# A change to a kernel

A Trainium2 kernel in raw Bass. Each change is traced through the code before it is run; then its result is given, and at the end why.

## The inputs

From the reference program:

~~~python
kernel_name = 'mk_gps_d1_gnn_r32_877eb1'
~~~

The reference program's inputs, by name, type and shape:

~~~text
x: float32 [625, 768]
src: int32 [10625]
dst: int32 [10625]
L0_gnn_W1s: float32 [768, 768]
L0_gnn_b1s: float32 [768]
L0_gnn_W1d: float32 [768, 768]
L0_gnn_b1d: float32 [768]
L0_gnn_attn1: float32 [8, 96]
L0_gnn_ln1_w: float32 [768]
L0_gnn_ln1_b: float32 [768]
L0_gnn_Wos: float32 [768, 768]
L0_gnn_bos: float32 [768]
L0_gnn_Wod: float32 [768, 768]
L0_gnn_bod: float32 [768]
L0_gnn_attno: float32 [1, 768]
L0_gnn_lno_w: float32 [768]
L0_gnn_lno_b: float32 [768]
L0_mix_qkv_w: float32 [2304, 768]
L0_mix_qkv_b: float32 [2304]
L0_mix_proj_w: float32 [768, 768]
L0_mix_proj_b: float32 [768]
L0_mix_proj_mat: float32 [256, 64]
L0_ffn_gate_weight: float32 [8, 768]
L0_ffn_gate_bias: float32 [8]
L0_ffn_w1: float32 [8, 512, 768]
L0_ffn_w2: float32 [8, 768, 512]
L0_ffn_w3: float32 [8, 512, 768]
L0_ffn_sw1: float32 [512, 768]
L0_ffn_sw2: float32 [768, 512]
L0_ffn_sw3: float32 [512, 768]
~~~

## The kernel

This version passes the check below. Parts that the changes do not touch are left out, as marked.

~~~python
from contextlib import ExitStack
import concourse.bass as bass
from concourse import mybir
ACT = mybir.ActivationFunctionType
ALU = mybir.AluOpType
AX = mybir.AxisListType
F32 = mybir.dt.float32
F32R = mybir.dt.float32r
F16 = mybir.dt.float16
I32 = mybir.dt.int32
N = 625
P = 125
T = N // P
D = 768
KC = D // 128
HALF = D // 2
# ... lines 17 to 28 left out
DX = D + HEADS1
MH = 12
MD = 64
# ... lines 32 to 38 stand in the diff
NB = (JOBS + 1) * BL
INTER = 512
IC = INTER // 128
# ... lines 42 to 44 left out
PIECE = 1536
def build(nc, x, src, dst, W1s, b1s, W1d, b1d, attn1, ln1_w, ln1_b, Wos, bos, Wod, bod, attno, lno_w,
          lno_b, qkv_wT, qk_bcols, v_brow, proj_wT, proj_b, proj_matT, gate_wT, gate_bias, moe_w, out):
    ctx = ExitStack()
    with ctx:
        def sem(name):
            return ctx.enter_context(nc.semaphore(name))
        def sb(name, shape, dt, stack=ctx):
            return stack.enter_context(nc.sbuf_tensor(name, shape, dt))
        def zone(tensors):
            with ExitStack() as here:
                return [sb(name, shape, dt, here) for name, shape, dt in tensors]
        def dram(name, shape, dt=F32):
            return nc.dram_tensor(name, shape, dt, kind="Internal").ap()
        WL = [DX, D + 1]
# ... lines 60 to 63 left out
        xf_rows = dram("xf_rows", (N, D))
        y_rows = dram("y_rows", (2 * N + 128, D))
        ident = sb("ident", [128, 128], F32)
        iota_i = sb("iota_i", [128, TP], I32)
# ... lines 68 to 87 left out
        qk_bias = sb("qk_bias", [128, 2 * KC], F32)
# ... lines 89 to 95 left out
        gate_w_raw = sb("gate_w_raw", [128, KC, 8], F32)
        gate_w_hi = sb("gate_w_hi", [128, KC, 8], F32R)
        gate_w_lo = sb("gate_w_lo", [128, KC, 8], F32R)
        ones_row = sb("ones_row", [1, P], F32)
        token_i = sb("token_i", [P, T, 2, 2], I32)
        token_f = sb("token_f", [P, T, 2, 2], F32)
        empty_i = sb("empty_i", [128, 1], I32)
# ... lines 103 to 109 left out
        numbers = sb("numbers", [P, 128], F32)
        job_count = sb("job_count", [P, 8], F32)
        job_end = sb("job_end", [P, 9], F32)
# ... lines 113 to 119 stand in the diff
        lower = sb("lower", [P, P], F32)
        ones = sb("ones", [P, P], F32)
        lst = sb("lst", [128, NB, 4], I32)
        gather_i = sb("gather_i", [128, BL], I32)
# ... lines 124 to 133 stand in the diff
        xt = sb("xt", [128, T * D], F32)
        xt_v = xt[:, 0:KC * N].rearrange("p (k n) -> p k n", k=KC)
        x2 = xt[0:P, :].rearrange("p (t d) -> p t d", t=T)
        (at,) = zone([("at", [128, 2, KC, TP], F32R)])
        mix_qt, mix_kt, mix_v, mix_kp, mix_kv = zone([
            ("mix_qt", [128, 2, N], F32), ("mix_kt", [128, 2, N], F32), ("mix_v", [P, 2, T, 2, MD + 1], F32),
# ... lines 140 to 147 stand in the diff
            ("wraw0", [128, KC, HALF], F32), ("wraw1", [128, KC, HALF], F32), ("fd_stage", [P, T, DX], F32)])
        ring_s, ring_d, hot_s, hot_d = zone([
            ("ring_s", [EP, G, DX], F32), ("ring_d", [EP, G, DX], F32),
            ("hot_s", [EP, G, TP], F16), ("hot_d", [EP, G, TP], F16)])
        _, mix_w, pmt, v_row, mix_out, mix_qp = zone([
            ("under_ring", [P, 2 * G * DX], F32), ("mix_w", [128, 2, KC, 3 * 128], F32),
            ("pmt", [128, MF], F32), ("v_row", [1, D], F32), ("mix_out", [P, T, MH, MD + 1], F32),
            ("mix_qp", [128, 2, 2, N], F32)])
        _, wraw9, wp8, wp9 = zone([
            ("under_ring2", [P, 2 * G * DX], F32), ("wraw9", [128, KC, HALF], F32),
            ("wp8", [128, 2, KC, HALF], F32R), ("wp9", [128, 2, KC, HALF], F32R)])
        wp, wraw = [wp0, wp1] * 4 + [wp8, wp9], [wraw0, wraw1] * 4 + [wraw8, wraw9]
        _, neg, elu_o_t, elu_m_t = zone([
            ("under_neg", [P, 6 * KC * HALF + T * DX], F32), ("neg", [128, NEG_W], F32),
            ("elu_o", [P, D], F32), ("elu_m", [P, D], F32)])
        dl2, dpt2, elu_o2, elu_m2 = zone([
            ("dl2", [P, T, N], F32), ("dpt2", [P, 4 * N], F32), ("elu_o2", [P, D], F32), ("elu_m2", [P, D], F32)])
        _, gnn, _, xf = zone([
            ("under_gnn", [P, 2 * G * DX], F32), ("gnn", [P, T, D], F32),
            ("under_xf", [P, 6 * 6 * INTER - 2 * G * DX - 2 * T * D], F32), ("xf", [P, T, D], F32)])
        (we,) = zone([("we", [128, 6, 6 * INTER], F32R)])
        _, eraw, silu = zone([("under_we", [128, 6 * 6 * INTER], F32), ("eraw", [128, 3, PIECE], F32),
                              ("silu", [128, 2, TP], F32)])
        (y_in,) = zone([("y_in", [P, T, 2, D], F32)])
        raws = [eraw[:, 0, :], eraw[:, 1, :], eraw[:, 2, :], raw3[:, :], raw4[:, :], raw5[:, :]]
        sb("zone_c", [128, 6 * 6 * INTER + 3 * PIECE + 2 * TP - T * D], F32)
        b1 = sb("b1", [P, T, D], F32)
        ps = ctx.enter_context(nc.psum_tensor("ps", [128, 8, 512], F32))
# ... lines 176 to 188 left out
        pool_turn = sem("pool_turn")
# ... lines 190 to 218 left out
        eraw_loaded = [sem(f"eraw_loaded{i}") for i in range(6)]
        dispatch_const, xf_stored = sem("dispatch_const"), sem("xf_stored")
        routed_ready, place_full, place_read = sem("routed_ready"), sem("place_full"), sem("place_read")
# ... lines 222 to 232 stand in the diff
        out_stored = sem("out_stored")
        step = sem("step")
        astep = sem("astep")
        def pt_psum(u):
            return ps[0:P, 2 * (u % 2):2 * (u % 2) + 2, :].rearrange("p a b -> p (a b)")[:, 512 - 4 * P:512 + P]
        def tr_psum(n, t):
            if n == 0:
                b = 2 * ((t + 2) % 4)
            elif n == 1:
                b = 6
            else:
                b = (0 if n == 3 else 4) + 2 * (t % 2)
            return (ps[:, b:b + 2, :].rearrange("p a b -> p (a b)")[:, 512 - 4 * P:512 + 2 * P]
# ... lines 246 to 267 stand in the diff
            return n * T + t + 1 if n < 2 else 2 * T + 2 * t + (n - 2) + 1
        block = ctx.enter_context(nc.Block())
        TABLE = 16 * len(PARTS) * T
# ... lines 271 to 281 left out
        def row(v):
            return v.rearrange("(a d) -> a d", a=1).to_broadcast([128, D])
        @block.sync
        def _(sp):
# ... lines 286 to 290 left out
            def load_half(q):
# ... lines 292 to 294 left out
                sp.dma_start(wraw[q][:, :, :], w.rearrange("(k p) n -> p k n", p=128)
                             [:, :, h * HALF:(h + 1) * HALF]).then_inc(raw_loaded[q % 2], 16)
# ... lines 297 to 369 left out
            sp.wait_ge(mix_full, mix_count("v", KC - 1, 0))
# ... lines 371 to 376 left out
            def load_piece(e, q, slot):
                sp.dma_start(raws[slot], moe_w[bass.ds(e, 1) if not isinstance(e, int) else slice(e, e + 1), q, :, :]
                             .rearrange("a p n -> (a p) n")).then_inc(eraw_loaded[slot], 16)
            def store_xf():
                for t in range(T):
                    sp.wait_ge(ln_done, 2 * T + t + 1)
                    for a, b in PARTS:
                        sp.dma_start(xf_rows[t * P + a:t * P + b, :], xf[a:b, t, :]).then_inc(xf_stored, 16)
            sp.wait_ge(xagain_used, 1)
            for q in range(6):
                if q == 3:
                    sp.wait_ge(agg_full[1], T)
# ... lines 389 to 417 stand in the diff
                                 .rearrange("(p j) d -> p j d", j=2)[a:b, :, :]).then_inc(y_loaded[t], 16)
            for t in range(T):
# ... lines 420 to 423 left out
        @block.gpsimd
        def _(pool):
            pool.memset(ident[:, :], 0.0).then_inc(const_ready, 1)
            pool.wait_ge(const_ready, 1)
            pool.affine_select(out=ident[:, :], in_=ident[:, :], compare_op=ALU.not_equal, fill=1.0, base=0,
# ... lines 429 to 442 left out
            def edges(l):
                def gather_src(t):
                    j = t % G
                    pool.indirect_dma_start(
                        out=ring_s[:, j, 0:WL[l]], out_offset=None, in_=table_src[l],
                        in_offset=bass.IndirectOffsetOnAxis(ap=src_i[:, t:t + 1], axis=0)).then_inc(gathered[j], 16)
                def gather_dst(t):
                    j = t % G
                    pool.indirect_dma_start(
                        out=ring_d[:, j, 0:WL[l]], out_offset=None, in_=table_dst[l],
                        in_offset=bass.IndirectOffsetOnAxis(ap=dst_i[:, t:t + 1], axis=0)).then_inc(gathered[j], 16)
                def scatter(t):
                    pool.indirect_dma_start(
                        out=dense_logits[l], out_offset=bass.IndirectOffsetOnAxis(ap=cell_i[:, t:t + 1], axis=0),
                        in_=logits[:, t, 0:HL[l]], in_offset=None).then_inc(scattered[t % W], 16)
# ... lines 458 to 472 left out
                        pool.wait_ge(scattered[t % W], scatters(l, t - W))
                    scatter(t)
# ... lines 475 to 508 stand in the diff
            def after(ins):
                ticks[0] += 1
# ... lines 511 to 515 left out
            def transposed_hi(n, t):
                cols = slice(t * P, (t + 1) * P)
                act.wait_ge(tr_full, n * T + t + 1)
                if n == 0:
                    act.copy(xt_v[:, :, cols], tr_psum(n, t))
                act.copy(at[:, 0, :, cols], tr_psum(n, t)).then_inc(tr_hi, 1)
            def weights_hi(qs):
                for q in qs:
# ... lines 524 to 526 left out
                    act.copy(wp[q][:, 0, :, :], wraw[q][:, :, :]).then_inc(w_hi, 1)
# ... lines 528 to 555 left out
            def dense(l):
# ... lines 557 to 576 left out
                for u in range(H * T + OUT_LAG[l] + (2 if l == 0 else 0)):
# ... lines 578 to 580 left out
                    if 0 <= v < H * T:
# ... lines 582 to 585 left out
                        act.copy(pt[:, m * N:(m + 1) * N], pt_psum(v)).then_inc(pt_copied[l], 1)
# ... lines 587 to 612 left out
            for n, (kind, r, h, i) in enumerate(MIX_STEPS):
# ... lines 614 to 618 left out
                if kind in ("q", "k"):
                    which, dstt = (0, mix_qt) if kind == "q" else (1, mix_kt)
                    c0, c1 = MIX_COLS[i]
                    last = act.activation(dstt[:, m, c0:c1], ps[:, b, 0:c1 - c0], ACT.Identity,
                                          bias=qk_bias[:, which * KC + r:which * KC + r + 1])
                elif kind == "v":
                    t0, t1 = (0, 4) if i == 0 else (4, T)
                    last = act.copy(mix_v[:, m, t0:t1, :, 0:MD],
                                    ps[0:P, b, 0:(t1 - t0) * 128].rearrange("p (t h d) -> p t h d", h=2, d=MD))
                elif kind == "kp":
                    t0, t1 = 2 * i, min(2 * i + 2, T)
                    last = features(mix_kp[:, h, t0:t1, :], ps[0:P, b, 0:(t1 - t0) * MF].rearrange("p (t m) -> p t m", m=MF))
                elif kind == "qp":
                    c0, c1 = MIX_COLS[i % 2]
                    last = features(mix_qp[:, h, i // 2, c0:c1], ps[:, b, 0:c1 - c0])
                elif kind == "kv":
                    last = act.copy(mix_kv[:, h, :, :], ps[:, b, 0:2 * (MD + 1)].rearrange("p (m d) -> p m d", m=2))
                else:
                    last = act.copy(mix_out[:, :, 2 * r + h, :], ps[0:P, b, 0:T * (MD + 1)].rearrange("p (t d) -> p t d", t=T))
# ... lines 638 to 643 left out
            act.copy(gate_w_hi[:, :, :], gate_w_raw[:, :, :]).then_inc(gw_hi, 1)
            def split_hi(g, qs):
                for q in qs:
                    if g is None:
                        act.wait_ge(eraw_loaded[q % 4], 16 * (q // 4 + 1))
                    else:
# ... lines 650 to 656 stand in the diff
            transposed_hi(3, 4)
            split_hi(None, (2, 3))
# ... lines 659 to 662 left out
            split_hi(None, (4, 5))
            for j in range(IC):
                a = 4 * (j % 2)
                act.wait_ge(up_full, j + 1)
                if j >= 2:
                    act.wait_ge(hid_lo, j - 1)
                act.activation(silu[:, j % 2, 0:314], ps[:, a, 0:314], ACT.Silu)
# ... lines 670 to 698 stand in the diff
            def after(ins):
                ticks[0] += 1
                ins.then_inc(step, 1)
                dve.wait_ge(step, ticks[0])
            def ln_stats(t, src):
                for h in range(2):
                    last = dve.bn_stats(stats[:, t, h, :], src[:, h * HALF:(h + 1) * HALF])
# ... lines 706 to 710 left out
            def normalise(t, src, dst):
                return dve.tensor_scalar(dst, src, mv[:, t, 0:1], rstd[:, t:t + 1], ALU.subtract, ALU.mult)
            def normalise_rows(t, v):
                after(dve.scalar_tensor_tensor(out=v, in0=v, scalar=mv[:, t, 0:1], in1=rows[0:P, 0, :],
                                               op0=ALU.subtract, op1=ALU.mult))
                return dve.scalar_tensor_tensor(out=v, in0=v, scalar=rstd[:, t:t + 1], in1=rows[0:P, 1, :],
                                                op0=ALU.mult, op1=ALU.add)
            def transposed_lo(n, t):
                cols = slice(t * P, (t + 1) * P)
                dve.wait_ge(tr_hi, n * T + t + 1)
                dve.tensor_tensor(at[:, 1, :, cols], tr_psum(n, t), at[:, 0, :, cols].bitcast(F32), ALU.subtract).then_inc(tr_lo, 1)
            def weights_lo(qs):
                for q in qs:
                    dve.wait_ge(w_hi, q + 1)
                    dve.tensor_tensor(wp[q][:, 1, :, :], wraw[q][:, :, :], wp[q][:, 0, :, :].bitcast(F32),
                                      ALU.subtract).then_inc(w_lo, 1)
            def products_out(q, dest, bias_row, name, attention=False, tiles=range(T)):
                h = q % 2
                dve.wait_ge(rows_loaded[name], 48 if name == "gat1" else 16)
                for t in tiles:
                    u = 5 * q + t
                    dve.wait_ge(mm_full, u + 1)
                    dve.tensor_tensor(dest[:, t, h * HALF:(h + 1) * HALF], ps[0:P, u % 4, 0:HALF],
                                      rows[0:P, bias_row, h * HALF:(h + 1) * HALF], ALU.add).then_inc(mm_used, 1)
# ... lines 735 to 773 left out
            dve.scalar_tensor_tensor(out=cell_i[:, :], in0=dst_f[:, :], scalar=float(N), in1=src_f[:, :],
                                     op0=ALU.mult, op1=ALU.add).then_inc(idx_ready, 1)
# ... lines 776 to 784 left out
            def scale_attention(l):
                dve.wait_ge(ext_ready, (2 * l + 2) * T)
                dve.tensor_scalar(rows[:, 2, :], rows[:, 2, :], 0.8, None, ALU.mult).then_inc(att_scaled, 1)
            def edge_sum(l, t):
                j = t % G
                dve.wait_ge(gathered[j], gathers(l, t))
                dve.tensor_tensor(ring_s[:, j, 0:WL[l]], ring_s[:, j, 0:WL[l]], ring_d[:, j, 0:WL[l]], ALU.add).then_inc(z_ready[l], 1)
            def edges_first():
# ... lines 793 to 796 left out
                def weigh(t):
                    dve.wait_ge(z_ready[0], t + 1)
                    v = ring_s[:, t % G, 0:D]
                    dve.scalar_tensor_tensor(out=v, in0=v, scalar=0.0, in1=rows[:, 2, :], op0=ALU.max, op1=ALU.mult).then_inc(mul_ready[0], 1)
                def heads(t):
                    dve.wait_ge(mul_ready[0], t + 1)
                    dve.tensor_reduce(head_sum[:, t % 2, :], ring_s[:, t % G, 0:D].rearrange("p (h d) -> p h d", h=HEADS1),
                                      AX.X, ALU.add).then_inc(sum_ready, 1)
                def total(t):
                    dve.wait_ge(sum_ready, t + 1)
                    dve.tensor_tensor(logits[:, t, :], head_sum[:, t % 2, :], ring_s[:, t % G, D:DX], ALU.add).then_inc(edge_done[0], 1)
# ... lines 808 to 819 left out
            def edges_second():
                def weigh(t):
                    dve.wait_ge(z_ready[1], t + 1)
                    j = t % G
                    dve.scalar_tensor_tensor(out=ring_d[:, j, 0:D], in0=ring_s[:, j, 0:D], scalar=0.0, in1=rows[:, 2, :],
                                             op0=ALU.max, op1=ALU.mult, accum_out=head_sum[:, t % 2, 0:1]).then_inc(mul_ready[1], 1)
                def total(t):
                    dve.wait_ge(mul_ready[1], t + 1)
                    dve.tensor_tensor(logits[:, t, 0:1], head_sum[:, t % 2, 0:1], ring_s[:, t % G, D:D + 1], ALU.add).then_inc(edge_done[1], 1)
# ... lines 829 to 836 left out
            def project():
                def divide():
# ... lines 839 to 841 left out
                    for t in range(T):
                        dve.tensor_tensor(b1[:, t, :].rearrange("p (h d) -> p h d", d=MD), mix_out[:, t, :, 0:MD],
                                          mix_rden[:, t, :].unsqueeze(2).to_broadcast([P, MH, MD]), ALU.mult).then_inc(mixo_done, 1)
# ... lines 845 to 852 left out
            def dense(l, dest):
# ... lines 854 to 861 left out
                def negate(c, h0=0, h1=H):
                    dve.tensor_scalar(mxv[:, c, h0:h1], mxv[:, c, h0:h1], -1.0, None, ALU.mult).then_inc(max_ready[l], 1)
# ... lines 864 to 946 left out
            def finish(c):
                o = gnn[:, c, :]
                ln_stats(c, o)
                ln_rstd(2, c)
                after(normalise_rows(c, o))
                after(dve.tensor_tensor(x2[:, c, :], x2[:, c, :], o, ALU.add))
                if c >= 2:
                    transposed_lo(3, c - 2)
                ln_stats(c, x2[:, c, :])
                ln_rstd(3, c)
                normalise(c, x2[:, c, :], xf[:, c, :]).then_inc(ln_done, 1)
# ... lines 958 to 973 left out
            dve.wait_ge(gw_hi, 1)
            dve.tensor_tensor(gate_w_lo[:, :, :], gate_w_raw[:, :, :], gate_w_hi[:, :, :].bitcast(F32), ALU.subtract).then_inc(gw_lo, 1)
# ... lines 976 to 987 stand in the diff
            split_lo(None, (2, 3))
            def cmp(o, a, b, op):
                after(dve.tensor_tensor(o, a, b, op))
            dve.wait_ge(gate_exp, 1)
            after(dve.tensor_scalar(gate_s[:, :, :], gate_s[:, :, :], 1.0, None, ALU.add))
            after(dve.reciprocal(gate_s[:, :, :], gate_s[:, :, :]))
            after(dve.tensor_tensor(gate_k[:, :, :], gate_s[:, :, :], gate_b[:, :].unsqueeze(1).to_broadcast([P, T, 8]), ALU.add))
            pairs = gate_k[:, :, :].rearrange("p t (g e) -> p t g e", e=2)
            after(dve.tensor_tensor(gate_g[:, :, :], pairs[:, :, :, 0], pairs[:, :, :, 1], ALU.add))
            def ranks(score, n):
                after(dve.memset(gate_r[:, :, 0:n], 0.0))
                for i in range(n):
# ... lines 1000 to 1005 left out
                    after(dve.tensor_tensor(gate_r[:, :, 0:n], gate_r[:, :, 0:n], gate_t[:, :, 0:n], ALU.add))
            ranks(gate_g, 4)
            after(dve.tensor_scalar(gate_t[:, :, 0:4], gate_r[:, :, 0:4], 2.0, -BIG, ALU.is_ge, ALU.mult))
            gt2 = gate_t[:, :, 0:4].unsqueeze(3).to_broadcast([P, T, 4, 2])
            after(dve.tensor_tensor(pairs, pairs, gt2, ALU.add))
            ranks(gate_k, 8)
            after(dve.tensor_scalar(gate_t[:, :, :], gate_r[:, :, :], 2.0, None, ALU.is_lt))
            after(dve.tensor_tensor(gate_s[:, :, :], gate_s[:, :, :], gate_t[:, :, :], ALU.mult))
            after(dve.tensor_reduce(gate_g[:, :, 0:1].rearrange("p t a -> p (t a)"), gate_s[:, :, :], AX.X, ALU.add))
            after(dve.tensor_scalar(gate_g[:, :, 0:1], gate_g[:, :, 0:1], 1e-6, None, ALU.add))
            after(dve.reciprocal(gate_g[:, :, 0:1], gate_g[:, :, 0:1]))
            after(dve.tensor_tensor(cw[:, :, 0:8], gate_s[:, :, :], gate_g[:, :, 0:1].to_broadcast([P, T, 8]), ALU.mult))
            dve.tensor_scalar(routed[:, :, :], gate_r[:, :, :], 2.0, None, ALU.is_lt).then_inc(routed_ready, 1)
            def entry(j, values, o):
                after(dve.tensor_scalar(step_f[:, :, :], gate_r[:, :, :], float(j), None, ALU.is_equal))
                after(dve.tensor_tensor(step_f[:, :, :], step_f[:, :, :], values, ALU.mult))
                after(dve.tensor_reduce(o, step_f[:, :, :], AX.X, ALU.add))
# ... lines 1023 to 1025 left out
            def places():
# ... lines 1027 to 1030 left out
                for t in range(T):
                    after(dve.tensor_tensor(before[:, t + 1, :], before[:, t, :], step_f[:, t, :], ALU.add))
                after(dve.tensor_scalar(job_count[:, :], before[:, T, :], 0.0, None, ALU.is_gt))
                for m in range(CAP, N, CAP):
                    after(dve.scalar_tensor_tensor(out=job_count[:, :], in0=before[:, T, :], scalar=float(m),
                                                   in1=job_count[:, :], op0=ALU.is_gt, op1=ALU.add))
                after(dve.memset(job_end[:, 0:1], 0.0))
                for e in range(ROUTED):
                    after(dve.tensor_tensor(job_end[:, e + 1:e + 2], job_end[:, e:e + 1], job_count[:, e:e + 1], ALU.add))
                after(dve.tensor_tensor(job_cmp[:, :, :], numbers[:, 0:JOBS + 1].unsqueeze(2).to_broadcast([P, JOBS + 1, 8]),
# ... lines 1041 to 1047 stand in the diff
                for m in range(256, N, 128):
                    after(dve.scalar_tensor_tensor(out=blocks_f[:, :, :], in0=place[:, :, :], scalar=float(m),
                                                   in1=blocks_f[:, :, :], op0=ALU.is_ge, op1=ALU.add))
                dve.scalar_tensor_tensor(out=place[:, :, :], in0=blocks_f[:, :, :], scalar=-128.0, in1=place[:, :, :],
                                         op0=ALU.mult, op1=ALU.add)
                after(dve.tensor_tensor(list_block[:, :, :], list_block[:, :, :], blocks_f[:, :, :], ALU.add))
# ... lines 1054 to 1060 left out
                for c in range(3):
                    v = (of_choice(2, NB) if c == 2 else
                         token_f[:, :, :, c].rearrange("p t j -> p (t j)").unsqueeze(2).to_broadcast([P, 2 * T, NB]))
                    last = dve.tensor_tensor(entries[:, :, :, c], block_hot[:, :, :], v, ALU.mult)
                last.then_inc(entries_ready, 1)
            def read_list():
                dve.wait_ge(list_full, 1)
                v = ps[:, 3, 400:400 + 3 * NB].rearrange("p (b c) -> p b c", c=3)
                dve.tensor_copy(lst[:, :, 0], v[:, :, 0])
                dve.tensor_copy(lst[:, :, 2].bitcast(F32), v[:, :, 2])
                after(dve.tensor_scalar(empty_row[:, :], v[:, :, 1], 0.0, empty_f[:, 0:1], ALU.is_equal, ALU.mult))
                dve.scalar_tensor_tensor(out=lst[:, :, 1], in0=v[:, :, 1], scalar=-1.0, in1=empty_row[:, :],
                                         op0=ALU.add, op1=ALU.add).then_inc(list_ready, 1)
            dve.wait_ge(xf_stored, 16 * len(PARTS) * T)
            split_lo(None, (4, 5))
            for j in range(IC):
                a = 4 * (j % 2) + 2
                dve.wait_ge(silu_done, j + 1)
                dve.tensor_tensor(silu[:, j % 2, 0:314], silu[:, j % 2, 0:314], ps[:, a, 0:314], ALU.mult)
                dve.tensor_tensor(silu[:, j % 2, 314:TP], silu[:, j % 2, 314:TP], ps[:, a + 1, 0:312], ALU.mult).then_inc(hid_f, 1)
                dve.wait_ge(hid_hi, j + 1)
                dve.tensor_tensor(hid[:, 1, j, :], silu[:, j % 2, :], hid[:, 0, j, :].bitcast(F32),
                                  ALU.subtract).then_inc(hid_lo, 1)
# ... lines 1084 to 1087 left out
            for u in range(10):
                if u in (0, 4):
                    split_lo(0, (0, 1) if u == 0 else (2, 3))
                t, h = u // 2, u % 2
# ... lines 1092 to 1125 stand in the diff
                    dve.tensor_tensor(x2[:, t, :], x2[:, t, :], y_in[:, t, j, :], ALU.add).then_inc(sum_done, 1)
                    if j == 0:
                        dve.wait_ge(sum_done, 2 * t + 1)
        @block.tensor
        def _(pe):
            def mm3(o, lt, r, start, stop):
                pe.matmul(o, lt(0), r(0), start=start, stop=False)
                pe.matmul(o, lt(0), r(1), start=False, stop=False)
                return pe.matmul(o, lt(1), r(0), start=False, stop=stop)
            def transposes(n, t, src):
# ... lines 1136 to 1142 left out
                elif n == 1:
                    pe.wait_ge(elu_min[0], 4)
                elif n == 3:
                    pe.wait_ge(pt_copied[1], T)
                for k in range(KC):
                    last = pe.transpose(tr_psum(n, t)[:, k, :], src[:, t, k * 128:(k + 1) * 128], ident[0:P, 0:P])
# ... lines 1149 to 1176 left out
            def count(j, start):
# ... lines 1178 to 1284 left out
            def gate_product(t):
                pe.wait_ge(tr_lo, 3 * T + t + 1)
                for k in range(KC):
                    last = mm3(ps[0:P, 7, t * 8:(t + 1) * 8], lambda s: at[:, s, k, t * P:(t + 1) * P],
                               lambda s: (gate_w_hi, gate_w_lo)[s][:, k, :], k == 0, k == KC - 1)
# ... lines 1290 to 1294 left out
                gate_product(t)
            transposes(3, 4, xf)
            gate_product(3)
# ... lines 1298 to 1304 stand in the diff
                if j >= 2:
                    pe.wait_ge(hid_f, j - 1)
                for m in range(2):
                    for n, (a, b_) in enumerate(((0, 314), (314, TP))):
# ... lines 1309 to 1311 left out
                        for k in range(KC):
                            last = mm3(ps[:, bank, 0:b_ - a], lambda s: w13[m][s][:, k, j * 128:(j + 1) * 128],
                                       lambda s: at[:, s, k, a:b_], k == 0, k == KC - 1)
                last.then_inc(up_full, 1)
                if j == 1:
                    pe.wait_ge(hid_f, 1)
                    pe.wait_ge(dispatch_const, 2)
                    pe.wait_ge(routed_ready, 1)
# ... lines 1320 to 1326 stand in the diff
                last = pe.matmul(ps[:, 3, 400:400 + 3 * NB], slot_hot[:, n, :], entries[:, n, :, :].rearrange("p b c -> p (b c)"),
                                 start=n == 0, stop=n == 2 * T - 1)
            last.then_inc(list_full, 1)
            for us in (range(4), range(4, 8), range(8, 10)):
                for k in range(IC):
                    if us[0] == 0:
                        pe.wait_ge(hid_lo, k + 1)
                    for u in us:
# ... lines 1335 to 1337 left out
                        if u >= 8 and k == 0:
                            pe.wait_ge(down_used, down_bank(u) + 1)
                        last = mm3(ps[0:P, down_bank(u), 0:HALF], lambda s: hid[:, s, k, t * P:(t + 1) * P],
                                   lambda s: w2v[s][:, k, h * HALF:(h + 1) * HALF], k == 0, k == IC - 1)
# ... lines 1342 to 1383 stand in the diff
    def features(r, h):
        return [("kp", r, h, i) for i in range(3)] + [("qp", r, h, i) for i in range(4)]
    steps = feed("q", 0) + feed("k", 0) + feed("v", 0)
    for r in range(KC):
# ... lines 1388 to 1401 left out
_ORDER = ['x', 'src', 'dst', 'W1s', 'b1s', 'W1d', 'b1d', 'attn1', 'ln1_w', 'ln1_b', 'Wos', 'bos', 'Wod', 'bod',
          'attno', 'lno_w', 'lno_b', 'qkv_wT', 'qk_bcols', 'v_brow', 'proj_wT', 'proj_b', 'proj_matT', 'gate_wT',
          'gate_bias', 'moe_w']
def lay_out(inputs):
# ... lines 1406 to 1410 left out
    g['x'], g['src'], g['dst'] = a['x'], a['src'], a['dst']
# ... lines 1412 to 1443 left out
~~~

## The check

Each version is built for the chip and then run in the instruction-level simulator with its race detector on. The run must end, and the outputs must be finite and agree with the reference within bounds. A version can fail by a data race, a semaphore race, a deadlock, NaN or inf, wrong values, a read of memory that it has not written, or a refusal by the build. The simulator fills memory that was never written with NaN and refuses most reads of bytes that still belong to an earlier tile.

## Change 1, to the kernel above

~~~diff
--- before.py
+++ after.py
@@ -32,7 +32,7 @@
 MF = 256
 EXPERTS = 9
 ROUTED = EXPERTS - 1
-CAP = 256
+CAP = 128
 BL = CAP // 128
 JOBS_MIN = -(-2 * N // CAP) // 2 * 2
 JOBS = -(-((2 * N + ROUTED * (CAP - 1)) // CAP) // 2) * 2
@@ -113,7 +113,7 @@
         job_cmp = sb("job_cmp", [P, JOBS + 1, 8], F32)
         job_expert_f = sb("job_expert_f", [P, JOBS + 1], F32)
         job_expert = sb("job_expert", [P, JOBS + 1], I32)
-        jobs_i = sb("jobs_i", [P, 1], I32)
+        jobs_i = sb("jobs_i", [P, 2], I32)
         blocks_f = sb("blocks_f", [P, T, 8], F32)
         list_block = sb("list_block", [P, T, 8], F32)
         before = sb("before", [P, T + 1, 8], F32)
@@ -124,10 +124,10 @@
         scatter_i = sb("scatter_i", [128, BL], I32)
         counts, rows = zone([("counts", [P, T, N], F32), ("rows", [128, 4, D], F32)])
         (hid,) = zone([("hid", [128, 2, IC, TP], F32R)])
-        hid_s, raw4, raw5, y_1 = zone([("hid_s", [128, 2, IC, CAP], F32R), ("raw4", [128, PIECE], F32),
-                                       ("raw5", [128, PIECE], F32), ("y_1", [128, D], F32)])
+        hid_t, hid_rows, raw4, raw5, y_sb = zone([("hid_t", [128, 2, IC, CAP], F32R), ("hid_rows", [128, INTER], F32),
+                                                   ("raw4", [128, PIECE], F32), ("raw5", [128, PIECE], F32), ("y_sb", [128, D], F32)])
         sb("zone_d", [128, T * N + 4 * D], F32)
-        raw3, xg = zone([("raw3", [128, PIECE], F32), ("xg", [128, BL, D], F32)])
+        raw3, xg = zone([("raw3", [128, PIECE], F32), ("xg", [128, D], F32)])
         _, slot_hot, entries = zone([("under_hot", [128, PIECE], F32), ("slot_hot", [P, 2 * T, 128], F32), ("entries", [P, 2 * T, NB, 3], F32)])
         fs = sb("fs", [P, T, DX], F32)
         (wraw8,) = zone([("wraw8", [128, KC, HALF], F32)])
@@ -140,8 +140,7 @@
             ("mix_kp", [P, 2, T, MF], F32), ("mix_kv", [128, 2, 2, MD + 1], F32)])
         dl1 = zone([("dl_a", [P, N * 8], F32), ("dl_b", [P, N * 8], F32), ("de_a", [P, 8, N], F32),
                     ("de_b", [P, 8, N], F32), ("under_raw", [P, 2 * KC * TP - 5000 + 1], F32), ("dpt", [P, 4 * N], F32)])
-        atg0, atg1, y_0 = zone([("atg0", [128, 2, KC, CAP], F32R), ("atg1", [128, 2, KC, CAP], F32R), ("y_0", [128, D], F32)])
-        atg, y_sb = [atg0, atg1], [y_0, y_1]
+        (atg,) = zone([("atg", [128, 2, KC, CAP], F32R)])
         sb("zone_a", [128, 2 * KC * TP], F32)
         wp0, wp1, wraw0, wraw1, fd_stage = zone([
             ("wp0", [128, 2, KC, HALF], F32R), ("wp1", [128, 2, KC, HALF], F32R),
@@ -222,11 +221,11 @@
         jobs_ready, entries_ready, list_full, list_ready = (sem(n) for n in ("jobs_ready", "entries_ready", "list_full", "list_ready"))
         landed = sem("landed")
         gather_i_ready, scatter_i_ready = sem("gather_i_ready"), sem("scatter_i_ready")
-        xg_loaded = [sem(f"xg_loaded{i}") for i in range(BL)]
+        xg_loaded, ht_full = sem("xg_loaded"), sem("ht_full")
         tg_full, tg_hi, tg_lo, w1_used = sem("tg_full"), sem("tg_hi"), sem("tg_lo"), sem("w1_used")
         y_loaded = [sem(f"y_loaded{t}") for t in range(T)]
         sum_done = sem("sum_done")
-        e_hi, e_lo = sem("e_hi"), sem("e_lo")
+        up_hi, up_lo, w2_hi, w2_lo = (sem(n) for n in ("up_hi", "up_lo", "w2_hi", "w2_lo"))
         up_full, silu_done, hid_f, hid_hi, hid_lo = (sem(n) for n in
             ("up_full", "silu_done", "hid_f", "hid_hi", "hid_lo"))
         down_full, down_used = sem("down_full"), sem("down_used")
@@ -246,22 +245,24 @@
                     .rearrange("p (k n) -> p k n", k=KC))
         def first(g):
             return isinstance(g, int) and g == 0
-        def jobs(eng, start, body):
+        def jobs(eng, start, body, finish):
             start()
             for g in range(2):
-                body(g, g)
+                body(g)
             with eng.Fori(1, JOBS_MIN // 2) as m:
                 for parity in range(2):
-                    body(2 * m + parity, parity)
+                    body(2 * m + parity)
             eng.wait_ge(jobs_ready, 1)
             count = eng.value_load(jobs_i[0:1, 0:1], min_val=JOBS_MIN, max_val=JOBS)
             with eng.Fori(JOBS_MIN // 2, JOBS // 2) as m:
                 for parity in range(2):
                     with eng.If(count > 2 * m + parity):
-                        body(2 * m + parity, parity)
-        def tg_psum(b):
-            return (ps[:, 4 + 2 * b:6 + 2 * b, :].rearrange("p a b -> p (a b)")[:, 1024 - D:1024]
+                        body(2 * m + parity)
+            finish(eng.value_load(jobs_i[0:1, 1:2], min_val=JOBS_MIN - 1, max_val=JOBS - 1))
+        def tg_psum():
+            return (ps[:, 2:4, :].rearrange("p a b -> p (a b)")[:, 1024 - D:1024]
                     .rearrange("p (k n) -> p k n", k=KC))
+        HT_BANK, DOWN_BANKS = 4, (5, 6)
         def down_bank(u):
             return u if u < 8 else u - 6
         def ln_count(n, t):
@@ -389,29 +390,36 @@
                 if q == 4:
                     store_xf()
                 if q >= 4:
-                    sp.wait_ge(e_lo, q - 3)
+                    sp.wait_ge(up_lo, q - 3)
                 load_piece(ROUTED, q, q % 4)
             def load_pieces(g, qs):
                 at_job = slice(g, g + 1) if isinstance(g, int) else bass.ds(g, 1)
                 e = sp.value_load(job_expert[0:1, at_job], min_val=0, max_val=ROUTED)
                 for q in qs:
-                    if not isinstance(g, int):
-                        sp.wait_ge(e_lo, 6 * g + q + 1)
-                    elif q < 4:
-                        sp.wait_ge(e_lo, (5, 6, 3, 4)[q])
+                    if q >= 4:
+                        if not first(g):
+                            sp.wait_ge(w2_lo, 2 * g + q - 3)
+                    elif not first(g):
+                        sp.wait_ge(up_lo, 4 * g + q + 1)
+                    elif q < 2:
+                        sp.wait_ge(w2_lo, q + 1)
+                    else:
+                        sp.wait_ge(up_lo, q + 1)
                     load_piece(e, q, q)
+            def load_job(g):
+                load_pieces(g + 1, range(4))
+                load_pieces(g, (4, 5))
             sp.wait_ge(jobs_ready, 1)
             load_pieces(0, range(4))
             sp.wait_ge(down_full, 10)
-            load_pieces(0, (4, 5))
+            load_job(0)
             with sp.Fori(1, JOBS_MIN) as g:
-                load_pieces(g, range(6))
+                load_job(g)
             count = sp.value_load(jobs_i[0:1, 0:1], min_val=JOBS_MIN, max_val=JOBS)
             with sp.Fori(JOBS_MIN, JOBS) as g:
                 with sp.If(count > g):
-                    load_pieces(g, range(6))
-            load_pieces(count, range(4))
-            sp.wait_ge(landed, 16 * BL * count)
+                    load_job(g)
+            sp.wait_ge(landed, 16 * count)
             for t in range(T):
                 for a, b in PARTS:
                     sp.dma_start(y_in[a:b, t, :, :], y_rows[2 * P * t:2 * P * (t + 1), :]
@@ -475,34 +483,35 @@
             edges(0)
             edges(1)
             def gather_tokens(g):
-                blocks = slice(BL * g, BL * g + BL) if isinstance(g, int) else bass.ds(BL * g, BL)
-                pool.tensor_copy(gather_i[:, :], lst[:, blocks, 0]).then_inc(gather_i_ready, 1)
+                block = slice(g, g + 1) if isinstance(g, int) else bass.ds(g, 1)
+                pool.tensor_copy(gather_i[:, :], lst[:, block, 0]).then_inc(gather_i_ready, 1)
                 pool.wait_ge(gather_i_ready, g + 1)
-                for b in range(BL):
-                    pool.sem_inc(pool_turn, 1)
-                    pool.indirect_dma_start(
-                        out=xg[:, b, :], out_offset=None, in_=xf_rows,
-                        in_offset=bass.IndirectOffsetOnAxis(ap=gather_i[:, b:b + 1], axis=0)).then_inc(xg_loaded[b], 16)
+                pool.sem_inc(pool_turn, 1)
+                pool.indirect_dma_start(
+                    out=xg[:, :], out_offset=None, in_=xf_rows,
+                    in_offset=bass.IndirectOffsetOnAxis(ap=gather_i[:, 0:1], axis=0)).then_inc(xg_loaded, 16)
+            def scatter_rows(g):
+                if not first(g):
+                    pool.wait_ge(landed, 16 * g)
+                pool.tensor_copy(scatter_i[:, :], lst[:, bass.ds(g, 1), 1]).then_inc(scatter_i_ready, 1)
+                pool.wait_ge(scatter_i_ready, g + 1)
+                pool.wait_ge(down_used, 2 * g + 12)
+                pool.sem_inc(pool_turn, 1)
+                pool.indirect_dma_start(
+                    out=y_rows, out_offset=bass.IndirectOffsetOnAxis(ap=scatter_i[:, 0:1], axis=0),
+                    in_=y_sb[:, :], in_offset=None).then_inc(landed, 16)
             def start():
                 pool.wait_ge(list_ready, 1)
                 pool.wait_ge(xf_stored, 16 * len(PARTS) * T)
                 gather_tokens(0)
-            def body(g, parity):
-                pool.wait_ge(tg_full, BL * g + BL)
+            def body(g):
+                pool.wait_ge(tg_full, g + 1)
                 gather_tokens(g + 1)
                 if not first(g):
-                    pool.wait_ge(landed, 16 * BL * g)
-                pool.tensor_copy(scatter_i[:, :], lst[:, bass.ds(BL * g, BL), 1]).then_inc(scatter_i_ready, 1)
-                pool.wait_ge(scatter_i_ready, g + 1)
-                for b in range(BL):
-                    pool.wait_ge(down_used, 4 * g + 10 + 2 * b + 2)
-                    if b > 0:
-                        pool.wait_ge(landed, 16 * BL * g + 16 * b)
-                    pool.sem_inc(pool_turn, 1)
-                    pool.indirect_dma_start(
-                        out=y_rows, out_offset=bass.IndirectOffsetOnAxis(ap=scatter_i[:, b:b + 1], axis=0),
-                        in_=y_sb[b][:, :], in_offset=None).then_inc(landed, 16)
-            jobs(pool, start, body)
+                    scatter_rows(g - 1)
+            def finish(last):
+                scatter_rows(last)
+            jobs(pool, start, body, finish)
         @block.scalar
         def _(act):
             ticks = [0]
@@ -650,7 +659,7 @@
                         act.wait_ge(eraw_loaded[q], 16 * g + 16 * (3, 3, 2, 2, 1, 1)[q])
                     src = raws[q % 4 if g is None else q]
                     m, h = q // 2, q % 2
-                    act.copy(we[:, 2 * m, h * PIECE:(h + 1) * PIECE], src).then_inc(e_hi, 1)
+                    act.copy(we[:, 2 * m, h * PIECE:(h + 1) * PIECE], src).then_inc(up_hi if q < 4 else w2_hi, 1)
             dense(1)
             split_hi(None, (0, 1))
             transposed_hi(3, 3)
@@ -670,29 +679,32 @@
                 act.activation(silu[:, j % 2, 314:TP], ps[:, a + 1, 0:312], ACT.Silu).then_inc(silu_done, 1)
                 act.wait_ge(hid_f, j + 1)
                 act.copy(hid[:, 0, j, :], silu[:, j % 2, :]).then_inc(hid_hi, 1)
-            def tokens_hi(g, parity):
-                for b in range(BL):
-                    act.wait_ge(tg_full, BL * g + b + 1)
-                    act.copy(atg[parity][:, 0, :, b * 128:(b + 1) * 128], tg_psum(b)).then_inc(tg_hi, 1)
+            def tokens_hi(g):
+                act.wait_ge(tg_full, g + 1)
+                act.copy(atg[:, 0, :, :], tg_psum()).then_inc(tg_hi, 1)
+            def hidden_hi(g):
+                act.wait_ge(ht_full, g + 1)
+                act.wait_ge(down_full, 2 * g + 10)
+                act.copy(hid_t[:, 0, :, :], ps[:, HT_BANK, :].rearrange("p (j n) -> p j n", j=IC)).then_inc(hid_hi, 1)
             def start():
                 act.wait_ge(up_full, IC)
                 split_hi(0, range(4))
-                tokens_hi(0, 0)
-            def body(g, parity):
-                act.wait_ge(down_full, 4 * g + 10)
-                split_hi(g, (4, 5))
+                tokens_hi(0)
+            def body(g):
+                if not first(g):
+                    hidden_hi(g - 1)
                 act.wait_ge(w1_used, g + 1)
                 split_hi(g + 1, (0, 1))
-                for j in range(IC):
-                    if j == IC - 2:
-                        tokens_hi(g + 1, 1 - parity)
-                    act.wait_ge(up_full, 4 * g + IC + j + 1)
-                    act.wait_ge(hid_lo, 4 * g + IC + j - 1)
-                    act.activation(silu[:, j % 2, 0:CAP], ps[:, j, 0:CAP], ACT.Silu).then_inc(silu_done, 1)
-                    act.wait_ge(hid_f, 4 * g + IC + j + 1)
-                    act.copy(hid_s[:, 0, j, :], silu[:, j % 2, 0:CAP]).then_inc(hid_hi, 1)
+                act.wait_ge(up_full, g + IC + 1)
+                act.wait_ge(hid_f, g + IC)
+                act.activation(silu[:, 0, 0:INTER], ps[:, 0, :], ACT.Silu).then_inc(silu_done, 1)
+                tokens_hi(g + 1)
                 split_hi(g + 1, (2, 3))
-            jobs(act, start, body)
+                act.wait_ge(down_full, 2 * g + 10)
+                split_hi(g, (4, 5))
+            def finish(last):
+                hidden_hi(last)
+            jobs(act, start, body, finish)
         @block.vector
         def _(dve):
             ticks = [0]
@@ -976,12 +988,15 @@
             dense(1, gnn)
             def split_lo(g, qs):
                 for q in qs:
-                    dve.wait_ge(e_hi, q + 1 if g is None else 6 * g + 6 + q + 1)
+                    if q < 4:
+                        dve.wait_ge(up_hi, q + 1 if g is None else 4 * g + q + 5)
+                    else:
+                        dve.wait_ge(w2_hi, q - 3 if g is None else 2 * g + q - 1)
                     src = raws[q % 4 if g is None else q]
                     m, h = q // 2, q % 2
                     part = slice(h * PIECE, (h + 1) * PIECE)
                     dve.tensor_tensor(we[:, 2 * m + 1, part], src, we[:, 2 * m, part].bitcast(F32),
-                                      ALU.subtract).then_inc(e_lo, 1)
+                                      ALU.subtract).then_inc(up_lo if q < 4 else w2_lo, 1)
             split_lo(None, (0, 1))
             transposed_lo(3, 3)
             transposed_lo(3, 4)
@@ -1041,7 +1056,8 @@
                                         job_end[:, 1:9].unsqueeze(1).to_broadcast([P, JOBS + 1, 8]), ALU.is_ge))
                 after(dve.tensor_reduce(job_expert_f[:, :], job_cmp[:, :, :], AX.X, ALU.add))
                 dve.tensor_copy(job_expert[:, :], job_expert_f[:, :])
-                dve.tensor_copy(jobs_i[:, :], job_end[:, 8:9]).then_inc(jobs_ready, 1)
+                dve.tensor_scalar(jobs_i[:, 1:2], job_end[:, 8:9], -1.0, None, ALU.add)
+                dve.tensor_copy(jobs_i[:, 0:1], job_end[:, 8:9]).then_inc(jobs_ready, 1)
                 after(dve.tensor_tensor(place[:, :, :], place[:, :, :], before[:, 0:T, :], ALU.add))
                 after(dve.tensor_scalar(list_block[:, :, :], job_end[:, 0:8].unsqueeze(1).to_broadcast([P, T, 8]), float(BL), None, ALU.mult))
                 after(dve.tensor_scalar(blocks_f[:, :, :], place[:, :, :], 128.0, None, ALU.is_ge))
@@ -1092,34 +1108,39 @@
                 dve.wait_ge(down_full, u + 1)
                 dve.tensor_tensor(x2[:, t, h * HALF:(h + 1) * HALF], x2[:, t, h * HALF:(h + 1) * HALF],
                                   ps[0:P, down_bank(u), 0:HALF], ALU.add).then_inc(down_used, 1)
-            def tokens_lo(g, parity):
-                for b in range(BL):
-                    cols = slice(b * 128, (b + 1) * 128)
-                    dve.wait_ge(tg_hi, BL * g + b + 1)
-                    dve.tensor_tensor(atg[parity][:, 1, :, cols], tg_psum(b), atg[parity][:, 0, :, cols].bitcast(F32),
-                                      ALU.subtract).then_inc(tg_lo, 1)
+            def tokens_lo(g):
+                dve.wait_ge(tg_hi, g + 1)
+                dve.tensor_tensor(atg[:, 1, :, :], tg_psum(), atg[:, 0, :, :].bitcast(F32), ALU.subtract).then_inc(tg_lo, 1)
+            def hidden_lo(g):
+                dve.wait_ge(hid_hi, g + IC + 1)
+                dve.tensor_tensor(hid_t[:, 1, :, :], ps[:, HT_BANK, :].rearrange("p (j n) -> p j n", j=IC),
+                                  hid_t[:, 0, :, :].bitcast(F32), ALU.subtract).then_inc(hid_lo, 1)
+            def weighted(g):
+                if not first(g):
+                    dve.wait_ge(landed, 16 * g)
+                w = lst[:, bass.ds(g, 1), 2].bitcast(F32)
+                for h in range(2):
+                    dve.wait_ge(down_full, 2 * g + h + 11)
+                    dve.tensor_scalar(y_sb[:, h * HALF:(h + 1) * HALF], ps[:, DOWN_BANKS[h], 0:HALF], w, None, ALU.mult).then_inc(down_used, 1)
             def start():
-                tokens_lo(0, 0)
-            def body(g, parity):
-                split_lo(g, (4, 5))
+                tokens_lo(0)
+            def body(g):
+                if not first(g):
+                    hidden_lo(g - 1)
                 split_lo(g + 1, (0, 1))
-                for j in range(IC):
-                    if j == IC - 2:
-                        tokens_lo(g + 1, 1 - parity)
-                    dve.wait_ge(silu_done, 4 * g + IC + j + 1)
-                    v = silu[:, j % 2, 0:CAP]
-                    dve.tensor_tensor(v, v, ps[:, j, CAP:2 * CAP], ALU.mult).then_inc(hid_f, 1)
-                    dve.wait_ge(hid_hi, 4 * g + IC + j + 1)
-                    dve.tensor_tensor(hid_s[:, 1, j, :], v, hid_s[:, 0, j, :].bitcast(F32), ALU.subtract).then_inc(hid_lo, 1)
+                dve.wait_ge(silu_done, g + IC + 1)
+                if not first(g):
+                    dve.wait_ge(ht_full, g)
+                dve.tensor_tensor(hid_rows[:, :], silu[:, 0, 0:INTER], ps[:, 1, :], ALU.mult).then_inc(hid_f, 1)
+                tokens_lo(g + 1)
                 split_lo(g + 1, (2, 3))
                 if not first(g):
-                    dve.wait_ge(landed, 16 * BL * g)
-                for u in range(4):
-                    b, h = u // 2, u % 2
-                    w = lst[:, bass.ds(BL * g + b, 1), 2].bitcast(F32)
-                    dve.wait_ge(down_full, 4 * g + 10 + u + 1)
-                    dve.tensor_scalar(y_sb[b][:, h * HALF:(h + 1) * HALF], ps[:, 4 + u, 0:HALF], w, None, ALU.mult).then_inc(down_used, 1)
-            jobs(dve, start, body)
+                    weighted(g - 1)
+                split_lo(g, (4, 5))
+            def finish(last):
+                hidden_lo(last)
+                weighted(last)
+            jobs(dve, start, body, finish)
             for t in range(T):
                 dve.wait_ge(y_loaded[t], 16 * len(PARTS))
                 for j in range(2):
@@ -1298,7 +1319,7 @@
             gate_product(4).then_inc(gate_full, 1)
             w13 = [[we[:, 2 * m + s, :].rearrange("p (k i) -> p k i", i=INTER) for s in range(2)] for m in range(2)]
             w2v = [we[:, 4 + s, :].rearrange("p (k d) -> p k d", d=D) for s in range(2)]
-            pe.wait_ge(e_lo, 4)
+            pe.wait_ge(up_lo, 4)
             for j in range(IC):
                 if j == 1:
                     pe.wait_ge(gate_exp, 1)
@@ -1320,7 +1341,7 @@
                     rt = routed[:, :, :].rearrange("p t e -> p (t e)")
                     pe.matmul(ps[0:P, 3, 320:360], lower[:, :], rt, start=True, stop=True)
                     pe.matmul(ps[0:P, 3, 360:400], ones[:, :], rt, start=True, stop=True).then_inc(place_full, 1)
-            pe.wait_ge(e_lo, 6)
+            pe.wait_ge(w2_lo, 2)
             pe.wait_ge(hid_f, IC - 1)
             pe.wait_ge(entries_ready, 1)
             for n in range(2 * T):
@@ -1342,42 +1363,49 @@
                         if k == IC - 1:
                             last.then_inc(down_full, 1)
             def transpose_tokens(g):
-                for b in range(BL):
-                    pe.wait_ge(xg_loaded[b], 16 * g + 16)
-                    for k in range(KC):
-                        last = pe.transpose(tg_psum(b)[:, k, :], xg[:, b, k * 128:(k + 1) * 128], ident[:, :])
-                    last.then_inc(tg_full, 1)
+                pe.wait_ge(xg_loaded, 16 * g + 16)
+                if not first(g):
+                    pe.wait_ge(tg_lo, g)
+                for k in range(KC):
+                    last = pe.transpose(tg_psum()[:, k, :], xg[:, k * 128:(k + 1) * 128], ident[:, :])
+                last.then_inc(tg_full, 1)
+            def up(m):
+                for k in range(KC):
+                    last = mm3(ps[:, m, :], lambda s: atg[:, s, k, :], lambda s: w13[m][s][:, k, :], k == 0, k == KC - 1)
+                return last
+            def transpose_hidden(g):
+                pe.wait_ge(hid_f, g + IC + 1)
+                for j in range(IC):
+                    last = pe.transpose(ps[:, HT_BANK, j * 128:(j + 1) * 128], hid_rows[:, j * 128:(j + 1) * 128], ident[:, :])
+                last.then_inc(ht_full, 1)
+            def down(g):
+                pe.wait_ge(w2_lo, 2 * g + 4)
+                pe.wait_ge(hid_lo, g + IC + 1)
+                pe.wait_ge(down_used, 2 * g + 10)
+                for h in range(2):
+                    for k in range(IC):
+                        last = mm3(ps[:, DOWN_BANKS[h], 0:HALF], lambda s: hid_t[:, s, k, :],
+                                   lambda s: w2v[s][:, k, h * HALF:(h + 1) * HALF], k == 0, k == IC - 1)
+                    last.then_inc(down_full, 1)
             def start():
                 pe.wait_ge(down_used, 10)
                 transpose_tokens(0)
-            def up(g, parity, m, j):
-                for k in range(KC):
-                    last = mm3(ps[:, j, m * CAP:(m + 1) * CAP], lambda s: w13[m][s][:, k, j * 128:(j + 1) * 128],
-                               lambda s: atg[parity][:, s, k, :], k == 0, k == KC - 1)
-                return last
-            def body(g, parity):
-                pe.wait_ge(e_lo, 6 * g + 6 + 2)
-                pe.wait_ge(tg_lo, BL * g + BL)
-                for j in range(IC):
-                    last = up(g, parity, 0, j)
-                last.then_inc(w1_used, 1)
-                pe.wait_ge(e_lo, 6 * g + 6 + 4)
-                for j in range(IC):
-                    if j == IC - 2:
-                        pe.wait_ge(down_used, 4 * g + 10)
-                        transpose_tokens(g + 1)
-                    up(g, parity, 1, j).then_inc(up_full, 1)
-                pe.wait_ge(e_lo, 6 * g + 6 + 6)
-                pe.wait_ge(tg_lo, BL * g + 2 * BL)
-                for k in range(IC):
-                    pe.wait_ge(hid_lo, 4 * g + IC + k + 1)
-                    for u in range(4):
-                        b, h = u // 2, u % 2
-                        last = mm3(ps[:, 4 + u, 0:HALF], lambda s: hid_s[:, s, k, b * 128:(b + 1) * 128],
-                                   lambda s: w2v[s][:, k, h * HALF:(h + 1) * HALF], k == 0, k == IC - 1)
-                        if k == IC - 1:
-                            last.then_inc(down_full, 1)
-            jobs(pe, start, body)
+            def body(g):
+                pe.wait_ge(up_lo, 4 * g + 6)
+                pe.wait_ge(tg_lo, g + 1)
+                pe.wait_ge(hid_f, g + IC)
+                up(0).then_inc(w1_used, 1)
+                if not first(g):
+                    transpose_hidden(g - 1)
+                pe.wait_ge(up_lo, 4 * g + 8)
+                up(1).then_inc(up_full, 1)
+                transpose_tokens(g + 1)
+                if not first(g):
+                    down(g - 1)
+            def finish(last):
+                transpose_hidden(last)
+                down(last)
+            jobs(pe, start, body, finish)
 def mixer_steps():
     def feed(kind, r):
         return [(kind, r, 0, i) for i in range(2)] if r < KC else []
~~~

### Trace

1. Hunks in order.
- CAP 256→128, so BL=1.
- jobs_i becomes [P,2].
- hid_t, hid_rows, raw4, raw5 and y_sb replace hid_s, raw4, raw5 and y_1.
- xg is one block; one atg replaces two.
- Semaphores: xg_loaded single, ht_full new, e_hi/e_lo split into up_*/w2_*.
- jobs() gains finish and drops parity; tg_psum moves to banks 2,3; HT_BANK is 4; DOWN_BANKS are 5,6.
- SP: new piece waits and load_job.
- Pool: one gather per job, scatter one job late.
- ACT: hidden_hi, one wide Silu.
- DVE: split_lo counts, jobs_i column 1, hidden_lo, weighted.
- PE: tokens on the output partitions, transpose_hidden, late down.

2. Constants. JOBS_MIN = 10 (1250/128 rounded up, even). JOBS: (1250+8*127)//128 = 17, rounded to 18. NB = 19. The list product spans ps bank 3 columns 400 to 457, inside 512. `numbers[:, 0:JOBS + 1]` needs 19 of 128. The count lies in 10..18, so `last` is in 9..17, matching its bounds. Job index g+1 reaches 18, the last entry of job_expert (19 wide) and of lst. With BL=1, list_block = job_end + block-of-128, which is one list block per job.

3. Overlays, in fp32 words.
- hid_t 0..1024, hid_rows ..1536, raw4 ..3072, raw5 ..4608, y_sb ..5376; zone_d holds 3125+3072 = 6197. Does any of it hit live hid (0..5008) or rows? SP has `sp.wait_ge(down_full, 10)` before raw4/raw5. DVE waited down_full 10 in its u loop. hidden_hi waits `down_full, 2 * g + 10`. The shared down products read hid last, and the printed rows readers in finish come earlier on DVE.
- atg is 1536 words in a 7512-word zone. ACT start waits up_full IC, so shared reads of at are over.
- xg is at 1536..2304 over slot_hot; pool start waits list_ready, after list_full.
- entries ends at 1536+1280+570 = 3386, under fs's 3880, taking DX = 776.

4. jobs_i column 1: the tensor_scalar has no increment, and the next DVE copy increments jobs_ready. Is the first write covered? Both are Vector instructions; the Trainium skill's VectorE page says the next op does not start until the pipe empties, but warns that this is no visibility fence. Every reader waits for the later instruction's completion, which in a strict FIFO follows the first's. The source job_end was fenced by `after`.

5. Weight counts. Shared gives up_lo 4, w2_lo 2. Job g's pieces 0,1 bring up_lo to 4g+6, pieces 2,3 to 4g+8, and w2_lo reaches 2g+4. PE waits exactly these. split_lo waits `4 * g + q + 5` (g=0,q=0: 5) and `2 * g + q - 1` (g=0,q=4: 3), both right. WAR on `we`: `w1_used, g + 1` before pieces 0,1; up_full g+5 before 2,3; down_full 2g+10 before 4,5 (all down products through g-1).

6. Raw slots. Job 0 q=0,1 wait w2_lo 1,2, because slots 0,1 last held shared q=4,5; q=2,3 wait up_lo 3,4. Job 1 q=0 waits up_lo 5, job 0's q=0. Job 1 q=4 waits w2_lo 3. eraw_loaded third, second and first fills match (3,3,2,2,1,1). SP loads job g+1's 0..3 before job g's 4,5: could that lock? They wait on job g's up_lo, done in DVE body g-1, so no. The last load_job loads index count, consumed by ACT and DVE in body count-1.

7. Token path. Gather g+1 waits tg_full g+1, so xg and gather_i are free and only one gather is in flight. transpose_tokens(g+1) waits tg_lo g+1, freeing banks 2,3. For g=0, `down_used, 10` frees them after shared u=8,9. tg_psum starts at bank 2 column 256, and no 128-wide transpose crosses a bank. tokens_hi(g+1) follows the up_full g+5 wait, so atg is no longer read; tokens_lo follows tg_hi g+2. A single atg therefore suffices.

8. Up and Silu. Output [128 tokens, 512] fills one bank exactly; stationary atg is 128x128 and moving is 512 columns, legal. PE's wait hid_f g+4 means banks 0,1 were consumed through g-1; g=0 is covered by down_used 10. Silu overwrites silu[:,0]: does the old hid_lo read of j=2 remain? ACT has passed tokens_hi(0), which depends on down_used 10, later on DVE than that read. Later jobs use hid_f g+4. hid_rows for g waits ht_full g, the transposes of g-1.

9. Hidden. transpose_hidden(g-1) needs hid_f g+4. Bank 4 reuse: PE's down(g-2) waited hid_lo g+3, so both readers had finished. hidden_hi(g) waits ht_full g+1 and down_full 2g+10; hidden_lo waits hid_hi g+5 = 4+g+1. ACT and DVE reads of bank 4 are serial. Four starting transposes in one bank do not accumulate, so cleared bits do no harm.

10. Down and scatter. down(g) waits down_used 2g+10, so banks 5,6 are free. weighted(g) waits landed 16g, then down_full 2g+11 and 2g+12. Scatter waits down_used 2g+12 and landed 16g before rewriting scatter_i, so landed's multiples come from one DMA at a time. finish handles count-1, and SP waits 16*count. y_in overlays `we`: the surplus splits for index count precede weighted(last) on DVE, so they are ordered before landed reaches that value.

11. Deadlock, middle body g=5.
- PE: up(0), transpose_hidden(4), up(1), transpose_tokens(6), down(4).
- ACT: hidden_hi(4) needs ht_full 5 and down_full 18, the latter from PE body 4.
- DVE: hidden_lo(4), split, hid_f, tokens_lo(6), weighted(4) needs landed 64 from scatter(3), pool body 4.
- Pool: gather(6) precedes scatter(4).
- down(4) needs w2_lo 12, from DVE's end of body 4, and hid_lo 9, early in DVE body 5.
- ACT's closing down_full 20 comes from down(4).

No cycle. Body 0 skips all g-1 work; body 1 passes integer 0, so the first() skips apply. finish needs only work already issued.

12. of_choice, block_hot and some other lines of the placement code are left out; nothing is concluded from them. Two more semaphore names are net added; the total cannot be formed.

13. Forecast: no fault found. The riskiest access is ACT's single-buffer rewrite of atg for job g+1, closed by `act.wait_ge(up_full, g + IC + 1)`; next is hid_rows, closed by `dve.wait_ge(ht_full, g)`. The version is expected to pass.

Verdict before the run: it passes the check (chance of passing: 84 in 100).

### Result

The version passed the check. It also gave the right result on a Trainium2 chip.

## Why change 1 passed

A near version deadlocked:

~~~text
DeadlockException: Deadlock detected!
simulate(): machine quiescent with 14 timeline(s) still parked — deadlock:
  Core 0: PL waits for an instruction of its own.
  The program has branches, so an instruction said to be still to come may never run.
  Core 0: PL is stuck at I-12014 (FusedRegOps, just before kernel.py:496): landed (Sem222) is 208 and must be >= 224. PL I-2695 (DMACopy, kernel.py:500) would add 16, but comes 6 instructions after this wait, on the same engine.
[cut]
~~~

From that version to this one (the hunks that bear on the fault; 3 others are left out):

~~~diff
--- before.py
+++ after.py
@@ -114,5 +114,5 @@
         job_expert_f = sb("job_expert_f", [P, JOBS + 1], F32)
         job_expert = sb("job_expert", [P, JOBS + 1], I32)
-        jobs_i = sb("jobs_i", [P, 1], I32)
+        jobs_i = sb("jobs_i", [P, 2], I32)
         blocks_f = sb("blocks_f", [P, T, 8], F32)
         list_block = sb("list_block", [P, T, 8], F32)
@@ -259,5 +259,5 @@
                     with eng.If(count > 2 * m + parity):
                         body(2 * m + parity)
-            finish(count+1)
+            finish(eng.value_load(jobs_i[0:1, 1:2], min_val=JOBS_MIN - 1, max_val=JOBS - 1))
         def tg_psum():
             return (ps[:, 2:4, :].rearrange("p a b -> p (a b)")[:, 1024 - D:1024]
@@ -510,6 +510,6 @@
                 if not first(g):
                     scatter_rows(g - 1)
-            def finish(count):
-                scatter_rows(count - 1)
+            def finish(last):
+                scatter_rows(last)
             jobs(pool, start, body, finish)
         @block.scalar
@@ -1057,5 +1057,6 @@
                 after(dve.tensor_reduce(job_expert_f[:, :], job_cmp[:, :, :], AX.X, ALU.add))
                 dve.tensor_copy(job_expert[:, :], job_expert_f[:, :])
-                dve.tensor_copy(jobs_i[:, :], job_end[:, 8:9]).then_inc(jobs_ready, 1)
+                dve.tensor_scalar(jobs_i[:, 1:2], job_end[:, 8:9], -1.0, None, ALU.add)
+                dve.tensor_copy(jobs_i[:, 0:1], job_end[:, 8:9]).then_inc(jobs_ready, 1)
                 after(dve.tensor_tensor(place[:, :, :], place[:, :, :], before[:, 0:T, :], ALU.add))
                 after(dve.tensor_scalar(list_block[:, :, :], job_end[:, 0:8].unsqueeze(1).to_broadcast([P, T, 8]), float(BL), None, ALU.mult))
~~~

Each scatter now runs one job late: `body(g)` issues `scatter_rows(g - 1)`, so one scatter is still owed after the loops. The easiest place to break is the index that `finish` gives it. Inside, `pool.wait_ge(landed, 16 * g)` is met only if g scatters have already landed.

The near version called `finish(count+1)`, and its Pool `finish` ran `scatter_rows(count - 1)` on that argument, so the index was the real count. The message shows `landed` at 208 and a wait for 224. That is 13 scatters done and index 14, so the count was 14. Bodies 1 to 13 had scattered jobs 0 to 12. The only increment left was the DMA after the wait in the same call, as the message says: "6 instructions after this wait, on the same engine".

Here DVE writes `job_end[:, 8:9]` plus -1.0 into `jobs_i[:, 1:2]`, and `finish` loads that column. On the same inputs it holds 13, the wait is for 208, which is already reached, and the last scatter brings `landed` to 224, the value of SP's `16 * count`. Column 1 is published by the `jobs_ready` increment on the Vector instruction behind it, and every engine that loads it has waited on `jobs_ready`. The deciding rule, that a wait cannot be met by an increment behind it on its own queue, comes from the message.

The trace in hindsight. The forecast was right. Step 10 decided it, with "finish handles count-1, and SP waits 16*count"; step 2 gave the range 9 to 17 and step 4 the publication of column 1. Step 11 is false in "finish needs only work already issued": in `finish`, `weighted(last)` waits for `down_full` at 2 * 13 + 11 = 37 for a count of 14, and only `down(last)` in PE's own `finish` raises it from 36. The order there is still free of a cycle. The trace never put a real count through `finish`. The pass settles the single `atg` and `hid_rows` reuse for the simulator, and the separate chip run gave right values. Step 12 concluded nothing from the left-out placement lines, and the result shows no fault in them.

To carry over. When a change defers part of each job to the next loop trip, run the closing call with a real count and compare the index it uses with the increments the loops have already issued; where the deferred part waits on the semaphore that it raises itself, an index one too high waits on its own increment.
